# A change to a kernel

A Trainium2 kernel in raw Bass. Each change is traced through the code before it is run; then its result is given, and at the end why.

## The inputs

From the reference program:

~~~python
kernel_name = 'mk_perceiver_d1_seqx_r8_b6b185'
~~~

The reference program's inputs, by name, type and shape:

~~~text
x: float32 [16, 32, 512]
ctx_4096: float32 [16, 512, 512]
L0_xattn_W_lin1: float32 [64, 256]
L0_xattn_b_lin1: float32 [64]
L0_xattn_W_lin2: float32 [64, 256]
L0_xattn_b_lin2: float32 [64]
L0_xattn_W_conv1: float32 [32, 64]
L0_xattn_W_conv2: float32 [64, 64]
L0_xattn_W_conv3: float32 [32, 128]
L0_attn_norm_w: float32 [512]
L0_attn_in_proj_w: float32 [18560, 512]
L0_attn_conv_w: float32 [10240, 4]
L0_attn_conv_b: float32 [10240]
L0_attn_dt_bias: float32 [128]
L0_attn_A_log: float32 [128]
L0_attn_Dp: float32 [128]
L0_attn_gnorm_w: float32 [8192]
L0_attn_out_proj_w: float32 [512, 8192]
L0_ffn_w1q: float32 [1376, 128]
L0_ffn_a1: float32 [2, 512]
L0_ffn_b1: float32 [1376, 2]
L0_ffn_w3q: float32 [1376, 128]
L0_ffn_a3: float32 [2, 512]
L0_ffn_b3: float32 [1376, 2]
L0_ffn_w2q: float32 [512, 344]
L0_ffn_a2: float32 [2, 1376]
L0_ffn_b2: float32 [512, 2]
~~~

## The kernel

This version passes the check below. Parts that the changes do not touch are left out, as marked.

~~~python
from contextlib import ExitStack
import concourse.bass as bass
from concourse import mybir
F32 = mybir.dt.float32
F16 = mybir.dt.float16
I32 = mybir.dt.int32
ALU = mybir.AluOpType
ACT = mybir.ActivationFunctionType
X = mybir.AxisListType.X
B, S, D = 16, 32, 512
N = D
C = S
NT = N // 128
M = 4
K = 10
# ... lines 16 to 18 left out
PTS = 3
SUBS = 15
GROUPS = 12
GP = PTS * SUBS
PADN = GP * GROUPS
NSUB = (N - LEAD) // PTS + 2
GC = 32 * SUBS
RUNS = (0, 0, LEAD), (LEAD + 1, LEAD, N)
EXT = LEAD * K + N + HALF - 1
# ... lines 28 to 33 left out
DT = D // 128
# ... lines 35 to 54 left out
def norm_and_keys(nc, io, scratch):
    with ExitStack() as ctx:
        def sb(name, shape, dt=F32):
            return ctx.enter_context(nc.sbuf_tensor(name, shape, dt))
        used = []
        def sem(name):
            used.append(ctx.enter_context(nc.semaphore(name)))
            return used[-1]
# ... lines 63 to 89 left out
        q_out = sem("q_out")
        q_in = sem("q_in")
# ... lines 92 to 101 left out
        def _(sp):
# ... lines 103 to 106 left out
            sp.dma_start(scratch["q"], ci[:, :]).then_inc(q_out, 16)
            sp.wait_ge(q_out, 16)
            sp.dma_start(qin[:, :, :], scratch["q"].rearrange("(k b) n -> k (b n)", k=3)
                         .rearrange("k (p i) -> p k i", p=128)).then_inc(q_in, 16)
# ... lines 111 to 123 left out
        def _(dve):
# ... lines 125 to 166 left out
            dve.wait_ge(q_in, 16)
# ... lines 168 to 209 left out
            v.tensor_tensor(lo[:, :, :], lo[:, :, :], idx[:, :].unsqueeze(1).to_broadcast([128, 4, P64]),
                            ALU.add).then_inc(keys_ready, 1)
def ranks(nc, io, scratch, rank):
    with ExitStack() as ctx:
        def sb(name, shape, dt=F32):
            return ctx.enter_context(nc.sbuf_tensor(name, shape, dt))
        used = []
        def sem(name):
            used.append(ctx.enter_context(nc.semaphore(name)))
            return used[-1]
# ... lines 220 to 227 left out
        sign = sb("sign", [128, NT, N], F16)
        minus = sb("minus", [128, 1], F16)
# ... lines 230 to 244 left out
        def _(sp):
# ... lines 246 to 248 left out
            with sp.Fori(0, B // 2) as i:
                for k in range(2):
                    sp.wait_ge(diff_ready, i * (2 * M * NT) + (k + 1) * M * NT)
                    for dst, src in ((hall, "hi"), (lall, "lo")):
                        sp.dma_start(dst[:, k, :, :],
                                     scratch[src][:, bass.ds(2 * i + k, 1), :].rearrange("m b n -> (m b) n")
# ... lines 255 to 276 left out
        def _(dve):
# ... lines 278 to 286 left out
            def step(k, at):
                if at(0):
                    b, i = at(0)
                    dve.wait_ge(all_in[k], 32 * i + 32)
                    for m in range(M):
                        for t in range(NT):
                            j = m * NT + t
                            dve.wait_ge(tallied, b * (M * NT) + (j + 1))
                            ins = v.scalar_tensor_tensor(
                                diff[:, j % 4, t * 128:], hall[:, k, m, t * 128:],
                                hcol[:, t, bass.ds(b + m * B, 1)], lall[:, k, m, t * 128:], ALU.subtract, ALU.add)
                            ins.then_inc(diff_ready, 1)
                if at(1):
                    (b, _), k = at(1), (k - 1) % 2
                    dve.wait_ge(sign_used, b * (M * (NT - 1)) + (M + 1) * (NT - 1))
                    v.tensor_copy(cols[:, :, :, bass.ds(b, 1)], pc[:, k, :, 0:M].unsqueeze(3)).then_inc(cols_read, 1)
# ... lines 303 to 311 left out
        def _(act):
# ... lines 313 to 315 left out
            with act.Fori(0, B) as b:
                for m in range(M):
                    for t in range(NT):
# ... lines 319 to 323 left out
                        ins = nc.scalar.activation(sign[:, t, t * 128:], diff[:, j % 4, t * 128:], ACT.Sign,
                                                   bias=lcol[:, t, bass.ds(b + m * B, 1)],
                                                   accum_out=tally[:, bass.ds(b + m * B, 1), t])
# ... lines 327 to 336 left out
def fold_weights(nc, io, layer, O, W):
    with ExitStack() as ctx:
        def sb(name, shape, dt=F32):
            return ctx.enter_context(nc.sbuf_tensor(name + layer, shape, dt))
        used = []
        def sem(name):
            used.append(ctx.enter_context(nc.semaphore(name + "_fw" + layer)))
            return used[-1]
# ... lines 345 to 365 left out
        def _(pe):
# ... lines 367 to 370 left out
            nc.tensor.transpose(pw[:, 2, 0:O], eff[0:O, 0:128], ident[0:O, 0:O])
            nc.tensor.transpose(pw[:, 3, 0:O], eff[0:O, 128:256], ident[0:O, 0:O]).then_inc(turned, 1)
        @block.vector
        def _(dve):
# ... lines 375 to 377 left out
            link(v.tensor_copy(W["bias"][:, :], pw[:, 1, 0:1]))
            link(v.tensor_reduce(W["amax"][:, :], pw[:, 0, 0:256], X, ALU.max, apply_absolute_value=True))
            link(v.tensor_scalar(W["amax"][:, :], W["amax"][:, :], 1e-30, None, ALU.max))
            link(v.reciprocal(inv[:, :], W["amax"][:, :]))
            v.tensor_scalar(eff[:, :], pw[:, 0, 0:256], inv[:, :], None, ALU.mult).then_inc(scaled, 1)
            dve.wait_ge(turned, 1)
            split16(v, link, W["center_hi"][:, 0:O], W["center_lo"][:, 0:O], pw[:, 2, 0:O])
            split16(v, link, W["neigh_hi"][:, 0:O], W["neigh_lo"][:, 0:O], pw[:, 3, 0:O])
# ... lines 386 to 393 left out
def gather_windows(nc, io, scratch, layer, feats, runs, perm, rank):
    with ExitStack() as ctx:
        def sb(name, shape, dt=F32):
            return ctx.enter_context(nc.sbuf_tensor(name + layer, shape, dt))
        used = []
        def sem(name):
            used.append(ctx.enter_context(nc.semaphore(name + "_gw" + layer)))
            return used[-1]
        H2 = EXT // 2
        ident = sb("ident_g", [32, 32])
        rep = sb("rep", [32, 128])
        place = sb("place", [128, EXT], F16)
        fb = sb("fb", [32, 2, N])
        t16 = sb("t16", [128, 2, NT * C], F16)
        l16 = sb("l16", [128, 2, NT * C], F16)
        FX = sb("FX", [128, 2, 2, M * NT * 128], F16)
        onehot = sb("onehot", [128, 2, M * NT, EXT], F16)
        ext = sb("ext", [128, 4, EXT])
        cen = sb("cen", [128, 4, PADN])
# ... lines 413 to 418 stand in the diff
        const_in = sem("const_in")
        zeroed = sem("zeroed")
        fx_zeroed = sem("fx_zeroed")
# ... lines 422 to 425 left out
        fx_ready = sem("fx_ready")
        hot_ready = sem("hot_ready")
        gathered = sem("gathered")
# ... lines 429 to 434 stand in the diff
        block = ctx.enter_context(nc.Block())
        def window_rows(eng, k, n, sem_):
            last = None
            for g0, g1, s0, s1 in ((0, 1, 2, SUBS), (1, GROUPS - 1, 0, SUBS),
                                   (GROUPS - 1, GROUPS, 0, NSUB - SUBS * (GROUPS - 1))):
                base = 44 + n + GP * g0 + PTS * s0
                at = ext[:, k, base:base + 1]
                ctr = cen[:, k, GP * g0 + PTS * s0 + n:GP * g0 + PTS * s0 + n + 1]
                G, U = g1 - g0, s1 - s0
                src = bass.AP(at.tensor, at.offset, [at.ap[0], [GP, G], [1, K], [PTS, U]])
                cbc = bass.AP(ctr.tensor, ctr.offset, [ctr.ap[0], [GP, G], [0, K], [PTS, U]])
                last = eng.tensor_tensor(QT[:, k, g0:g1, n * K:(n + 1) * K, s0:s1], src, cbc, ALU.subtract)
                last.then_inc(sem_, 1)
            U = 2 if n < LEAD - PTS else 1
            at = ext[:, k, K * n:K * n + 1]
            ctr = cen[:, k, n:n + 1]
            src = bass.AP(at.tensor, at.offset, [at.ap[0], [1, K], [K * PTS, U]])
            cbc = bass.AP(ctr.tensor, ctr.offset, [ctr.ap[0], [0, K], [PTS, U]])
            eng.tensor_tensor(QT[:, k, 0, n * K:(n + 1) * K, 0:U], src, cbc, ALU.subtract).then_inc(sem_, 1)
        @block.sync
        def _(sp):
            sp.dma_start(ident[:, :], io["ident"][0:32, 0:32]).then_inc(const_in, 16)
            sp.dma_start(rep[:, :], io["rep"]).then_inc(const_in, 16)
            sp.dma_start(place[:, :], io["place"]).then_inc(const_in, 16)
            def step(k, at):
                if at(0):
                    b, _ = at(0)
                    sp.wait_ge(f_used, b + 1)
                    for s0, n0, n1 in runs:
                        sp.dma_start(fb[:, k % 2, n0:n1], feats[:, bass.ds(b, 1), s0:s0 + n1 - n0]
                                     .rearrange("c b n -> c (b n)")).then_inc(f_in[k % 2], 16)
                if at(3):
                    (b, _), k = at(3), (k - 3) % 4
                    sp.wait_ge(q_v, b * QV + 5 * QV)
                    sp.dma_start(scratch["q16"][bass.ds(b * GROUPS, GROUPS), :, :].rearrange("g p x -> p g x"),
# ... lines 470 to 478 stand in the diff
            nc.gpsimd.memset(cen16[:, :, :], 0.0).then_inc(zeroed, 1)
# ... lines 480 to 486 stand in the diff
            for hl in range(2):
                v.memset(FX[:, hl, :, :].bitcast(F32), 0.0).then_inc(fx_zeroed, 1)
            dve.wait_ge(const_in, 48)
            dve.wait_ge(fx_zeroed, 2)
            dve.sem_inc(l16_ready, 2)
            dve.sem_inc(q_v, 4 * QV)
            def step(k, at):
                if at(0):
# ... lines 495 to 502 left out
                    for hl, src in enumerate((t16, l16)):
                        fx = FX[:, hl, h, 0:1]
                        dst = bass.AP(fx.tensor, fx.offset, [fx.ap[0], [NT * 128 + 1, M], [M, NT * C]])
                        v.tensor_copy(dst, src[:, h, :].unsqueeze(1).to_broadcast([128, M, NT * C]))\
                            .then_inc(fx_ready, 1)
                    for m in range(M):
                        for t in range(NT):
                            v.tensor_scalar(onehot[:, h, m * NT + t, :], place[:, :],
                                            rank[:, bass.ds(b + perm[m] * B, 1), t], None,
                                            ALU.is_equal).then_inc(hot_ready, 1)
                if at(2):
                    (b, i), k = at(2), (k - 2) % 4
# ... lines 515 to 521 stand in the diff
        @block.tensor
        def _(pe):
            pe.wait_ge(const_in, 48)
            pe.sem_inc(f_used, 2)
            pe.sem_inc(gathered, 2)
            def step(k, at):
# ... lines 528 to 537 left out
                if at(1):
# ... lines 539 to 543 left out
                    for e in range(2):
                        for n in range(2 * M * NT):
                            hl, mt = n // (M * NT), n % (M * NT)
                            last = nc.tensor.matmul(pext[:, h, e, 0:H2], FX[:, hl, h, mt * 128:(mt + 1) * 128],
                                                    onehot[:, h, mt, e * H2:(e + 1) * H2],
# ... lines 549 to 552 left out
        def _(act):
            act.sem_inc(cen_ready, 2)
            act.sem_inc(ext_ready, 2)
            act.wait_ge(zeroed, 2)
# ... lines 557 to 563 stand in the diff
                        nc.scalar.activation(cen16[:, k, s0:s0 + n1 - n0], pcen[:, k % 2, n0:n1], ACT.Copy)
                        last = nc.scalar.activation(cen[:, k, s0:s0 + n1 - n0], pcen[:, k % 2, n0:n1], ACT.Copy)
                    last.then_inc(cen_ready, 1)
                if at(1):
                    (b, _), k = at(1), (k - 1) % 4
                    act.wait_ge(gathered, b + 3)
# ... lines 570 to 580 stand in the diff
    BW = 32 * SEG
    PB = 512 // BW
    NBK = -(-SUBS // PB)
    with ExitStack() as ctx:
        def sb(name, shape, dt=F32):
            return ctx.enter_context(nc.sbuf_tensor(name + layer, shape, dt))
        def ps(name, shape):
            return ctx.enter_context(nc.psum_tensor(name + layer, shape, F32))
        used = []
# ... lines 590 to 600 stand in the diff
        E = sb("E", [128, ND, GC])
        Z = sb("Z", [128, ND, SUBS])
# ... lines 603 to 609 stand in the diff
        pH = ps("pH", [128, 2, 512])
        const_in = sem("const_in")
# ... lines 612 to 618 stand in the diff
        max_ready = sem("max_ready")
        exped = sem("exped")
        summed = sem("summed")
        r_ready = sem("r_ready")
        probs = sem("probs")
        turned = sem("turned_p")
        vs_ready = sem("vs_ready")
        mixed = sem("mixed")
# ... lines 627 to 631 left out
        def pack(r, k):
            return r * (U // SL) + k // SL
        def blocks(p, at, width):
            flat = pQ[:, p, :, 0:PB * BW].rearrange("p c (s x) -> p c s x", x=BW)[:, :, :, at:at + width]
            if PB * BW < 512 or SUBS % PB == 0:
                return flat
            return pQ[:, p, :, :].rearrange("p c (s x) -> p (c s) x", x=BW)[:, 0:SUBS, at:at + width]
        def like(tile, width):
            if PB * BW < 512 or SUBS % PB == 0:
                return tile.rearrange("p (c s x) -> p c s x", c=NBK, x=width)
# ... lines 642 to 649 stand in the diff
                    kq = k % 8
                    sp.wait_ge(zeroed, kq // 2 + 1)
                    sp.wait_ge(projected, t + 2)
                    src = scratch["q16"][bass.ds(t, 2), :, :].rearrange("g p x -> p g x")
# ... lines 654 to 685 stand in the diff
                                         start=False, stop=True, skip_group_check=True)
                        last = nc.tensor.matmul(pQ[:, p, u // PB, o:o + BW], qx[u], qm[u],
                                                start=False, stop=True, skip_group_check=True)
                    last.then_inc(projected, 1)
# ... lines 690 to 712 stand in the diff
            steps(pe, step, T, U)
        @block.vector
        def _(dve):
            v = nc.vector
# ... lines 717 to 725 stand in the diff
                if at(1):
                    (t, _), p = at(1), (k - 1) % ND
                    dve.wait_ge(scores_out, t + 3)
                    dve.wait_ge(shifted, t + 1)
# ... lines 730 to 733 left out
                    dve.wait_ge(exped, t + 1 + ND)
                    v.tensor_reduce(Z[:, p, :], E[:, p, :].rearrange("p (s x) -> p s x", x=32), X,
                                    ALU.add).then_inc(summed, 1)
# ... lines 737 to 743 stand in the diff
                    dve.wait_ge(summed, t + 1)
                    v.reciprocal(R[:, p, :], Z[:, p, :]).then_inc(r_ready, 1)
                if at(7) and (k - 7) % SL == SL - 1:
                    (_, r), k6 = at(7), (k - 7) % U
                    q, p = pack(r, k6), k6 // SL % 2
                    dve.wait_ge(copied, q + 3)
                    dve.wait_ge(squared, q + 3)
                    v.tensor_reduce(hmax[:, bass.ds(q * GP, GP)],
                                    Hs[:, p, :].rearrange("p (n j) -> p n j", j=K), X, ALU.max).then_inc(hmax_done, 1)
            steps(dve, step, T, U)
        @block.gpsimd
        def _(pool):
            pool.sem_inc(probs, ND)
            pool.sem_inc(shifted, ND)
            def step(k, at):
                if at(1):
# ... lines 760 to 762 left out
                    nc.gpsimd.tensor_tensor(Dm[:, p, :].rearrange("p (s x) -> p s x", x=32),
                                            Sc[:, p, :].rearrange("p (s x) -> p s x", x=32),
                                            mx[:, p, :].unsqueeze(2).to_broadcast([128, SUBS, 32]),
                                            ALU.subtract).then_inc(shifted, 1)
                if at(4):
                    (t, _), p = at(4), (k - 4) % ND
                    pool.wait_ge(r_ready, t + 1)
                    pool.wait_ge(turned, t + 1 + NA - ND)
                    nc.gpsimd.tensor_tensor(A[:, p, :].rearrange("p (s x) -> p s x", x=32),
                                            E[:, p, :].rearrange("p (s x) -> p s x", x=32),
                                            R[:, p, :].unsqueeze(2).to_broadcast([128, SUBS, 32]),
# ... lines 774 to 776 left out
        def _(act):
            act.sem_inc(vs_ready, 2)
# ... lines 779 to 782 left out
            def step(k, at):
                if at(1):
# ... lines 785 to 787 left out
                    nc.scalar.activation(like(Sc[:, (k - 1) % ND, :], 32), blocks(p, 0, 32), ACT.Copy)\
                        .then_inc(scores_out, 1)
                if at(1):
# ... lines 791 to 802 stand in the diff
                if at(3):
                    (t, _), p = at(3), (k - 3) % ND
                    act.wait_ge(shifted, t + 1 + ND)
                    act.wait_ge(probs, t + 1)
                    nc.scalar.activation(E[:, p, :], Dm[:, p, :], ACT.Exp, scale=32.0 ** -0.5).then_inc(exped, 1)
                if at(7) and (k - 7) % SL == SL - 1:
                    (_, r), k6 = at(7), (k - 7) % U
                    q, p = pack(r, k6), k6 // SL % 2
                    act.wait_ge(copied, q + 3)
                    act.wait_ge(squared, q + 1)
                    nc.scalar.activation(junk[:, p, :], Hs[:, p, :], ACT.Square,
                                         accum_out=stat[:, 1, bass.ds(q, 1)]).then_inc(squared, 1)
            steps(act, step, T, U)
def instance_norm(nc, io, scratch, layer, O, W, hmax, stat, dst):
    SL = 128 // O
    PK = GROUPS // SL
    with ExitStack() as ctx:
        def sb(name, shape, dt=F32):
            return ctx.enter_context(nc.sbuf_tensor(name + layer, shape, dt))
        used = []
        def sem(name):
            used.append(ctx.enter_context(nc.semaphore(name + "_in" + layer)))
            return used[-1]
        merge = sb("merge", [128, 128])
        part = sb("part", [128, 2, B])
# ... lines 828 to 845 left out
        def _(pe):
            pe.wait_ge(merge_in, 16)
            pe.wait_ge(part_ready, 1)
            nc.tensor.matmul(pm[:, 0:2 * B], merge[:, :], part[:, :, :].rearrange("p a b -> p (a b)"),
# ... lines 850 to 855 left out
        def _(dve):
            v = nc.vector
            link = chain(dve, v_chain)
            amax, bias = W["amax"][:, :], W["bias"][:, :]
            v.tensor_reduce(part[:, :, :], stat[:, :, :].rearrange("p a (b g) -> p a b g", g=PK), X, ALU.add)\
# ... lines 861 to 863 left out
            link(v.tensor_scalar(tot[:, :, :], pm[:, 0:2 * B].rearrange("p (a b) -> p a b", a=2), 1.0 / (N * K), None,
# ... lines 865 to 872 left out
            for b in range(B):
                y = hmax[:, b * PK * GP:(b + 1) * PK * GP]
# ... lines 875 to 877 left out
        def _(sp):
            sp.dma_start(merge[:, :], io["merge" + layer]).then_inc(merge_in, 16)
            sp.wait_ge(y_ready, 1)
            for sl in range(SL):
                sp.dma_start(dst.rearrange("c b (q l x) -> c (b q) l x", l=SL, x=GP)[:, :, sl, :],
                             hmax[sl * O:(sl + 1) * O, :].rearrange("p (q x) -> p q x", x=GP)).then_inc(stored, 16)
            sp.wait_ge(stored, 16 * SL)
def join_features(nc, io, scratch):
    with ExitStack() as ctx:
        def sb(name, shape, dt=F32):
            return ctx.enter_context(nc.sbuf_tensor(name, shape, dt))
        used = []
        def sem(name):
            used.append(ctx.enter_context(nc.semaphore(name)))
            return used[-1]
# ... lines 893 to 959 left out
def cross_attention(nc, io, scratch):
    with ExitStack() as ctx:
        def sb(name, shape, dt=F32):
            return ctx.enter_context(nc.sbuf_tensor(name, shape, dt))
# ... lines 964 to 967 left out
        for layer, O, feats, runs, perm, dst in (
                ("1", C, f0, ((0, 0, N),), (2, 0, 3, 1), scratch["f1"]),
                ("2", 2 * C, scratch["f1"], RUNS, (1, 3, 0, 2), scratch["f2"])):
            with ExitStack() as lctx:
                def lsb(name, shape, dt=F32):
                    return lctx.enter_context(nc.sbuf_tensor(name + layer, shape, dt))
                W = {n: lsb(n, [128, O], F16) for n in ("neigh_hi", "neigh_lo", "center_hi", "center_lo")}
                W["amax"] = lsb("amax", [128, 1])
                W["bias"] = lsb("bias", [128, 1])
                hmax = lsb("hmax", [128, B * PADN * O // 128])
                stat = lsb("stat", [128, 2, B * GROUPS * O // 128])
                fold_weights(nc, io, layer, O, W)
                gather_windows(nc, io, scratch, layer, feats, runs, perm, rank)
                window_attention(nc, io, scratch, layer, O, W, hmax, stat)
                instance_norm(nc, io, scratch, layer, O, W, hmax, stat, dst)
        join_features(nc, io, scratch)
def row_norm(nc, v, link, act_sqrt, src, dst, st, mv, tmp):
    for t in range(TT):
        link(v.bn_stats(st[:, t, :], src[:, t, :]))
# ... lines 987 to 990 left out
    for t in range(TT):
        link(v.tensor_scalar(dst[:, t, :], src[:, t, :], mv[:, t, 0:1], rstd[:, t:t + 1],
                             ALU.subtract, ALU.mult))
def mamba_prepare(nc, io, scratch, P):
    with ExitStack() as ctx:
        def sb(name, shape, dt=F32):
            return ctx.enter_context(nc.sbuf_tensor(name, shape, dt))
        used = []
        def sem(name):
            used.append(ctx.enter_context(nc.semaphore(name)))
            return used[-1]
# ... lines 1002 to 1015 left out
        sp_ = sb("sp", [128, 6, TOK])
# ... lines 1017 to 1047 left out
        def _(sp):
            sp.dma_start(x1[:, :, :], scratch["x1"].rearrange("(t p) d -> p t d", p=128)).then_inc(x_in, 16)
            for dst, src in ((P["conv"][:, :], io["conv"]), (ident[:, :], io["ident"]), (later[:, :], io["later"]), (upto[:, :], io["upto"]),
                             (nw[:, :], io["norm_w"]), (wdt[:, :, :], io["in_proj"][2 * CT_ + 2 * GR]),
                             (hp[:, :], io["head_par"])):
                sp.dma_start(dst, src).then_inc(w_in, 16)
# ... lines 1054 to 1075 left out
        def _(dve):
# ... lines 1077 to 1115 left out
            for q in range(TT):
                if q >= 2:
                    dve.wait_ge(seg_ready, 8 * (q - 1))
                v.tensor_tensor(R[:, q % 2, :, :], atok[:, q, :].unsqueeze(2).to_broadcast([128, HEADS, S]),
                                upto[:, :].unsqueeze(1).to_broadcast([128, HEADS, S]), ALU.mult).then_inc(r_ready, 1)
# ... lines 1121 to 1147 left out
def conv_taps(v, dve, out, padded, par, tile, c_done, count):
    cw = [par[:, bass.ds(tile * 5 + i, 1)] for i in range(5)]
# ... lines 1150 to 1153 left out
def mamba_states(nc, io, scratch, P):
    with ExitStack() as ctx:
        def sb(name, shape, dt=F32):
            return ctx.enter_context(nc.sbuf_tensor(name, shape, dt))
        used = []
        def sem(name):
            used.append(ctx.enter_context(nc.semaphore(name)))
            return used[-1]
        NB = 2 * GR
        W = sb("W_s", [128, 2, DT, 128])
# ... lines 1164 to 1169 left out
        c_in = sem("c_in_s")
# ... lines 1171 to 1181 left out
        def _(sp):
            sp.dma_start(causal[:, :], io["causal"]).then_inc(c_in, 16)
            def step(k, at):
                if at(0):
                    t, r = at(0)
                    sp.wait_ge(projected, t + 1)
                    sp.dma_start(W[:, k, :, :], io["in_proj"][bass.ds(t + 2 * CT_, 1), :, :, :]
# ... lines 1189 to 1212 left out
        def _(act):
# ... lines 1214 to 1216 left out
            def step(k, at):
                if at(0):
# ... lines 1219 to 1221 left out
                    nc.scalar.activation(XP[:, k, :, TAPS - 1:], pp[:, k, :].rearrange("p (b s) -> p b s", b=B),
                                         ACT.Copy).then_inc(padded, 1)
# ... lines 1224 to 1230 left out
        def _(dve):
# ... lines 1232 to 1242 left out
            dve.wait_ge(c_in, 16)
# ... lines 1244 to 1248 left out
def mamba_mix(nc, io, scratch, P):
    T, U = CT_, TPG
    with ExitStack() as ctx:
        def sb(name, shape, dt=F32):
            return ctx.enter_context(nc.sbuf_tensor(name, shape, dt))
# ... lines 1254 to 1256 left out
        def sem(name):
            used.append(ctx.enter_context(nc.semaphore(name)))
            return used[-1]
# ... lines 1260 to 1286 left out
        const_in = sem("const_in_m")
# ... lines 1288 to 1304 left out
        mixed = sem("mixed_m")
# ... lines 1306 to 1328 left out
        def _(sp):
            sp.dma_start(ident[:, :], io["ident"]).then_inc(const_in, 16)
            sp.dma_start(chan[:, :, :], io["chan"]).then_inc(const_in, 16)
            def step(k, at):
# ... lines 1333 to 1339 left out
                if at(4):
                    (t, _), k3 = at(4), (k - 4) % U
                    sp.wait_ge(wo_split, t + 1)
                    sp.dma_start(Wo[:, k3 % 2, :], io["out_proj"][bass.ds(t, 1), :, :]
                                 .rearrange("a p o -> (a p) o")).then_inc(o_in[k3 % 2], 16)
            steps(sp, step, T, U)
        @block.tensor
        def _(pe):
            pe.sem_inc(gate_mm, 4)
            pe.sem_inc(hid_mm, 4)
            pe.sem_inc(mixed, 2)
            pe.sem_inc(out_mm, 2)
            pe.wait_ge(const_in, 32)
# ... lines 1353 to 1359 left out
            def step(k, at):
# ... lines 1361 to 1399 left out
                if at(2):
# ... lines 1401 to 1409 left out
                    last.then_inc(mixed, 1)
            steps(pe, after_split(step), T, U)
        @block.scalar
        def _(act):
# ... lines 1414 to 1419 left out
            act.wait_ge(const_in, 32)
            for d in range(DT):
                nc.scalar.activation(h16[:, 0, d, :], P["hT"][:, d, :], ACT.Copy).then_inc(h_high, 1)
            def step(k, at):
# ... lines 1424 to 1428 left out
                if at(3):
                    (t, r), k3 = at(3), (k - 3) % U
                    act.wait_ge(out_mm, t + 1)
                    act.wait_ge(o_in[k3 % 2], loads(k3, r))
# ... lines 1433 to 1435 left out
                    nc.scalar.activation(yw[:, k3 % 2, 0, :], yg[:, k3 % 2, :], ACT.Copy,
                                         scale=chan[:, 1, bass.ds(t, 1)]).then_inc(yw_high, 1)
                    act.wait_ge(sq_summed, t + 1)
                    nc.scalar.activation(sq[:, k3 % 2, :], yg[:, k3 % 2, :], ACT.Square).then_inc(sq_ready, 1)
# ... lines 1440 to 1443 left out
                if at(0):
# ... lines 1445 to 1447 left out
                    nc.scalar.activation(XP[:, k % 2, :, TAPS - 1:], pX[:, :].rearrange("p (b s) -> p b s", b=B),
                                         ACT.Copy, scale=2.0 ** -10).then_inc(padded, 1)
# ... lines 1450 to 1464 left out
        def _(dve):
# ... lines 1466 to 1478 left out
            dve.wait_ge(const_in, 32)
# ... lines 1480 to 1484 left out
            def step(k, at):
                if at(3):
                    (t, r), k3 = at(3), (k - 3) % U
                    dve.wait_ge(mixed, t + 3)
# ... lines 1489 to 1495 left out
                    v.tensor_tensor(yg[:, k3 % 2, :], y[:, k3 % 2, :], sg[:, k3 % 4, :], ALU.mult).then_inc(yg_ready, 1)
# ... lines 1497 to 1520 left out
                if at(1):
                    (t, r), k1 = at(1), (k - 1) % U
                    dve.wait_ge(hid_turned, t + 1)
                    dve.wait_ge(mixed, t + 1)
# ... lines 1525 to 1528 left out
                if at(3):
                    (t, r), k3 = at(3), (k - 3) % U
                    dve.wait_ge(yw_high, t + 3)
                    v.scalar_tensor_tensor(yw[:, k3 % 2, 1, :], yg[:, k3 % 2, :], chan[:, 1, bass.ds(t, 1)],
                                           yw[:, k3 % 2, 0, :], ALU.mult, ALU.subtract).then_inc(yw_ready, 1)
                    dve.wait_ge(wo_high, t + 1)
                    v.scalar_tensor_tensor(Wo16[:, k3 % 2, 1, :], Wo[:, k3 % 2, :], 2.0 ** 10,
                                           Wo16[:, k3 % 2, 0, :], ALU.mult, ALU.subtract).then_inc(wo_split, 1)
# ... lines 1537 to 1542 left out
            def split_step(k, at):
                if at(1):
                    (t, _), k1 = at(1), (k - 1) % U
                    for i, raw in ((0, Wg), (1, Wh)):
                        dve.wait_ge(w_high, t * 2 + i + 1)
                        v.scalar_tensor_tensor(W16[:, i, k1 % 4, 1, :, :], raw[:, k1 % 2, :, :], 2.0 ** 10,
                                               W16[:, i, k1 % 4, 0, :, :], ALU.mult, ALU.subtract).then_inc(w_split, 1)
# ... lines 1550 to 1552 left out
        def _(pool):
# ... lines 1554 to 1556 left out
            def step(k, at):
                if at(1):
                    (t, r), k1 = at(1), (k - 1) % U
                    pool.wait_ge(mixed, t + 1)
                    for h in range(2):
                        nc.gpsimd.tensor_tensor(
                            MT[:, k1 % 2, h, :, :].rearrange("p q (b i) -> p q b i", b=4),
                            P["cb"][:, bass.ds(r, 1), :, :].rearrange("p g q (b i) -> p (g q) b i", b=4),
                            P["decay"][:, :, bass.ds(t * 2 + h, 1), :].to_broadcast([128, TT, 4, S]),
                            ALU.mult).then_inc(mt_ready, 1)
                if at(3):
                    (t, r), k3 = at(3), (k - 3) % U
                    pool.wait_ge(sq_ready, t + 3)
                    if k3 == 0:
                        if not (isinstance(r, int) and r == 0):
                            pool.wait_ge(ssq_mm, r)
                        nc.gpsimd.tensor_tensor(sqsum[:, 0, :], sq[:, 0, :], zero[:, :].to_broadcast([128, TOK]),
                                                ALU.add).then_inc(sq_summed, 1)
                    else:
                        pool.wait_ge(sq_summed, t + 2)
                        nc.gpsimd.tensor_tensor(sqsum[:, k3 % 2, :], sqsum[:, 1 - k3 % 2, :], sq[:, k3 % 2, :],
                                                ALU.add).then_inc(sq_summed, 1)
            steps(pool, after_split(step), T, U)
def feed_forward(nc, io, scratch, P, out):
    with ExitStack() as ctx:
        def sb(name, shape, dt=F32):
            return ctx.enter_context(nc.sbuf_tensor(name, shape, dt))
        used = []
        def sem(name):
            used.append(ctx.enter_context(nc.semaphore(name)))
            return used[-1]
# ... lines 1588 to 1592 left out
        W16 = sb("W16_f", [128, 2, 2, FFH], F16)
        w2 = sb("w2_f", [FP, FR, D])
        W2 = sb("W2_f", [FP, 2, FR, D], F16)
        a13 = sb("a13", [128, DT, LR])
        b13 = sb("b13_f", [LR, FFH])
        bh = sb("bh_f", [LR, FFH], F16)
        B16 = sb("B16_f", [LR, FFH], F16)
        rows = sb("rows_f", [LR, 4])
        a2 = sb("a2_f", [FP, HT, 2])
        A2 = sb("A2_f", [FP, HT, 4], F16)
# ... lines 1603 to 1610 left out
        X16 = sb("X16_f", [128, 2, TOK], F16)
        lh = sb("lh_f", [LR, 2, TOK])
        L16 = sb("L16_f", [LR, TOK], F16)
# ... lines 1614 to 1616 left out
        u16 = sb("u16_f", [FP, 2, 2, TOK], F16)
        uf = sb("uf_f", [FP, FR, TOK])
        uf16 = sb("uf16_f", [FP, 2, FR, TOK], F16)
# ... lines 1620 to 1681 left out
        def _(act):
            act.wait_ge(w_in, 32)
            nc.scalar.activation(W16[:, 0, 0, :], w13[:, 0, :], ACT.Copy, scale=UP).then_inc(w_high, 1)
            nc.scalar.activation(W16[:, 1, 0, :], w13[:, 1, :], ACT.Copy, scale=UP).then_inc(w_high, 1)
            act.wait_ge(b_in, 32)
            nc.scalar.activation(bh[:, :], b13[:, :], ACT.Copy, scale=UP).then_inc(b_high, 1)
# ... lines 1688 to 1690 left out
            nc.scalar.activation(A2[:, :, 0:2], a2[:, :, :], ACT.Copy, scale=UP).then_inc(w2_high, 1)
            nc.scalar.activation(W2[:, 0, :, :], w2[:, :, :], ACT.Copy, scale=UP).then_inc(w2_high, 1)
            act.wait_ge(xf_ready, 1)
            nc.scalar.activation(X16[:, 0, :], xf[:, :], ACT.Copy).then_inc(x_high, 1)
            for n in range(HT):
# ... lines 1696 to 1702 left out
                nc.scalar.activation(u16[:, n % 2, 0, :], u_of(n), ACT.Copy).then_inc(u_high, 1)
                if n % 4 == 3 and n >= 4:
                    act.wait_ge(uf_ready, 3 * (n // 4))
                    nc.scalar.activation(uf16[:, 0, n // 4 - 1, :], uf[:, n // 4 - 1, :], ACT.Copy).then_inc(uf_high, 1)
            act.wait_ge(uf_ready, 3 * FR)
            nc.scalar.activation(uf16[:, 0, FR - 1, :], uf[:, FR - 1, :], ACT.Copy).then_inc(uf_high, 1)
# ... lines 1709 to 1838 left out
        def sb(name, shape):
            return ctx.enter_context(nc.sbuf_tensor(name, shape, F32))
# ... lines 1841 to 1853 left out
def constants():
# ... lines 1855 to 1860 left out
    lead = np.minimum(e % K, e // K + LEAD)
    place = np.where(e < LEAD * K, lead, np.minimum(e - LEAD * K, N - 1))
# ... lines 1863 to 1869 left out
    for layer, O in (("1", C), ("2", 2 * C)):
        c["merge" + layer] = (tok[:, None] % O == tok[None, :] % O).astype(np.float32)
# ... lines 1872 to 1874 left out
    c["maskL"] = np.array([[1024.0 * (i % 32 // K == n) for i in range(128)] for n in range(PTS)], np.float16)
    c["maskR"] = np.tile(np.array([-1024.0 * (x // K != n) for n in range(PTS)], np.float16), (1, SUBS))
    return c
def kernel(**inputs):
# ... lines 1879 to 1912 left out
    io = {k: nc.dram_tensor("in_" + k, v.shape, mybir.dt.from_np(v.dtype), kind="ExternalInput").ap()
          for k, v in arrays.items()}
    out = nc.dram_tensor("out_0_dram", (B, S, D), F32, kind="ExternalOutput").ap()
    def dram(name, shape, dt=F32):
        return nc.dram_tensor("scratch_" + name, shape, dt).ap()
# ... lines 1918 to 1923 stand in the diff
    return r.results[0]["out_0_dram"]
~~~

## The check

Each version is built for the chip and then run in the instruction-level simulator with its race detector on. The run must end, and the outputs must be finite and agree with the reference within bounds. A version can fail by a data race, a semaphore race, a deadlock, NaN or inf, wrong values, a read of memory that it has not written, or a refusal by the build. The simulator fills memory that was never written with NaN and refuses most reads of bytes that still belong to an earlier tile.

## Change 1, to the kernel above

~~~diff
--- before.py
+++ after.py
@@ -413,6 +413,7 @@
         cen16 = sb("cen16", [128, 4, PADN], F16)
         qt = sb("QT", [128, 4, GROUPS * GC], F16)
         QT = qt[:, :, :].rearrange("p b (g x s) -> p b g x s", g=GROUPS, x=32)
+        qs = sb("QS", [128, 2, GROUPS, SUBS, 32], F16)
         ptok = ctx.enter_context(nc.psum_tensor("ptok" + layer, [128, 2, 512], F32))
         pcen = ctx.enter_context(nc.psum_tensor("pcen" + layer, [128, 2, 512], F32))
         pext = ctx.enter_context(nc.psum_tensor("pext" + layer, [128, 2, 2, 512], F32))
@@ -429,6 +430,7 @@
         ext_ready = sem("ext_ready")
         cen_ready = sem("cen_ready")
         q_v = sem("q_v")
+        q_turned = sem("q_turned")
         q_out = [sem(f"q_out{k}") for k in range(4)]
         QV = 12
         ctx.callback(clear, nc, used)
@@ -470,9 +472,12 @@
                                  QT[:, k, :, :, :].rearrange("p g x s -> p g (x s)")).then_inc(q_out[k], 16)
                     sp.dma_start(scratch["c16"][bass.ds(b * GROUPS, GROUPS), :, :].rearrange("g p x -> p g x"),
                                  cen16[:, k, :].rearrange("p (g x) -> p g x", g=GROUPS)).then_inc(q_out[k], 16)
+                    sp.wait_ge(q_turned, b + 1)
+                    sp.dma_start(scratch["r16"][bass.ds(b * GROUPS, GROUPS), :, :].rearrange("g p x -> p g x"),
+                                 qs[:, k % 2, :, :, :].rearrange("p g s x -> p g (s x)")).then_inc(q_out[k], 16)
             steps(sp, step, B, 4)
             for k in range(4):
-                sp.wait_ge(q_out[k], 32 * (B // 4) + 32)
+                sp.wait_ge(q_out[k], 48 * (B // 4) + 48)
         @block.gpsimd
         def _(pool):
             nc.gpsimd.memset(cen[:, :, :], 0.0).then_inc(zeroed, 1)
@@ -480,7 +485,7 @@
             nc.gpsimd.memset(qt[:, :, :].bitcast(F32), 0.0).then_inc(zeroed, 1)
             pool.wait_ge(zeroed, 3)
             for k in range(4):
-                pool.sem_inc(q_out[k], 32)
+                pool.sem_inc(q_out[k], 48)
         @block.vector
         def _(dve):
             v = nc.vector
@@ -515,7 +520,7 @@
                     dve.wait_ge(zeroed, 3)
                     dve.wait_ge(ext_ready, b + 3)
                     dve.wait_ge(cen_ready, b + 3)
-                    dve.wait_ge(q_out[k], i * 32 + 32)
+                    dve.wait_ge(q_out[k], i * 48 + 48)
                     for n in range(PTS):
                         window_rows(v, k, n, q_v)
             steps(dve, step, B, 4)
@@ -557,7 +562,7 @@
             def step(k, at):
                 if at(0):
                     b, i = at(0)
-                    act.wait_ge(q_out[k], i * 32 + 32)
+                    act.wait_ge(q_out[k], i * 48 + 48)
                     act.wait_ge(q_v, b * QV + QV)
                     act.wait_ge(f_used, b + 3)
                     for s0, n0, n1 in RUNS:
@@ -570,11 +575,18 @@
                     act.wait_ge(q_v, b * QV + QV)
                     nc.scalar.activation(ext[:, k, :].rearrange("p (e x) -> p e x", e=2), pext[:, k % 2, :, 0:H2],
                                          ACT.Copy).then_inc(ext_ready, 1)
+                if at(3):
+                    (b, i), k = at(3), (k - 3) % 4
+                    act.wait_ge(q_v, b * QV + 5 * QV)
+                    act.wait_ge(q_out[(k + 2) % 4], (i + k // 2) * 48)
+                    nc.scalar.activation(qs[:, k % 2, :, :, :], QT[:, k, :, :, :].rearrange("p g x s -> p g s x"),
+                                         ACT.Copy).then_inc(q_turned, 1)
             steps(act, step, B, 4)
 def window_attention(nc, io, scratch, layer, O, W, hmax, stat):
     T = B * GROUPS
     SL = 128 // O
-    U = 4 * SL
+    U = 48
+    RV = 4 * SL
     ND = 4
     NA = 2 * SL
     SEG = 1 + O // 32
@@ -590,11 +602,11 @@
         def sem(name):
             used.append(ctx.enter_context(nc.semaphore(name + "_wa" + layer)))
             return used[-1]
-        maskL = sb("maskL", [PTS, 128], F16)
-        maskR = sb("maskR", [PTS, GC], F16)
+        maskL = sb("maskL", [128, 128], F16)
+        maskR = sb("maskR", [128, GC], F16)
         QX = sb("QX", [128, 8, 4 * GC], F16)
         QM = sb("QM", [128, 8, SEG, GC], F16)
-        CT = sb("CT", [128, U, GP], F16)
+        CT = sb("CT", [128, RV, GP], F16)
         Sc = sb("Sc", [128, ND, GC])
         mx = sb("mx", [128, ND, SUBS])
         Dm = sb("Dm", [128, ND, GC])
@@ -603,7 +615,7 @@
         R = sb("R", [128, ND, SUBS])
         A = sb("Ap", [128, ND, GC])
         AT = sb("AT", [128, NA, GC])
-        Vs = sb("Vs", [128, U, SUBS * O])
+        Vs = sb("Vs", [128, RV, SUBS * O])
         Hs = sb("Hs", [128, 2, SUBS * PTS * K])
         junk = sb("junk", [128, 2, SUBS * PTS * K])
         pQ = ps("pQ", [128, 2, NBK, 512])
@@ -612,7 +624,7 @@
         zeroed = sem("zeroed")
         wide_ready = sem("wide_ready")
         q_in = [sem(f"q_in{k}") for k in range(4)]
-        c_in = [sem(f"c_in{k}") for k in range(U // 2)]
+        c_in = [sem(f"c_in{k}") for k in range(RV // 2)]
         scores_out = sem("scores_out")
         shifted = sem("shifted")
         projected = sem("projected")
@@ -642,8 +654,9 @@
             return tile.rearrange("p (s x) -> p s x", x=width)
         @block.sync
         def _(sp):
-            sp.dma_start(maskL[:, :], io["maskL"]).then_inc(const_in, 16)
-            sp.dma_start(maskR[:, :], io["maskR"]).then_inc(const_in, 16)
+            for c in range(NBK):
+                sp.dma_start(maskL[32 * c:32 * c + PTS, :], io["maskL"]).then_inc(const_in, 16)
+                sp.dma_start(maskR[32 * c:32 * c + PTS, :], io["maskR"]).then_inc(const_in, 16)
             def step(k, at):
                 if at(0) and k % 2 == 0:
                     t, _ = at(0)
@@ -654,32 +667,35 @@
                     for h in range(4):
                         sp.dma_start(QX[32 * h:32 * h + 32, kq:kq + 2, h * GC:(h + 1) * GC],
                                      src[32 * h:32 * h + 32, :, :]).then_inc(q_in[kq // 2], 16)
-                    sp.dma_start(QM[:, kq:kq + 2, 0, :], src).then_inc(q_in[kq // 2], 16)
+                    sp.dma_start(QM[:, kq:kq + 2, 0, :], scratch["r16"][bass.ds(t, 2), :, :]
+                                 .rearrange("g p x -> p g x")).then_inc(q_in[kq // 2], 16)
                 if at(2) and k % 2 == 0:
                     (t, r), k = at(2), (k - 2) % U
                     sp.wait_ge(mixed, pack(r, k + 1) + 1)
+                    k = k % RV
                     sp.dma_start(CT[:, k:k + 2, :], scratch["c16"][bass.ds(t, 2), :, :]
                                  .rearrange("g p x -> p g x")).then_inc(c_in[k // 2], 16)
             steps(sp, step, T, U)
         @block.tensor
         def _(pe):
             pe.sem_inc(projected, 8)
-            pe.sem_inc(mixed, U // SL)
-            pe.wait_ge(const_in, 32)
+            pe.sem_inc(mixed, RV // SL)
+            pe.wait_ge(const_in, 32 * NBK)
             pe.wait_ge(wide_ready, SEG - 1)
             def step(k, at):
                 if at(0):
                     t, r = at(0)
                     p, kq = k % 2, k % 8
                     qx = [QX[:, kq, :].rearrange("p (c s) -> p c s", s=SUBS)[:, :, u] for u in range(SUBS)]
-                    qm = [QM[:, kq, :, :].rearrange("p c (x s) -> p c x s", s=SUBS)[:, :, :, u] for u in range(SUBS)]
+                    qm = [QM[:, kq, :, 32 * u:32 * u + 32] for u in range(SUBS)]
                     pe.wait_ge(q_in[kq // 2], (r * (U // 8) + k // 8) * 80 + 80)
                     pe.wait_ge(scores_out, t + 1)
                     pe.wait_ge(vs_ready, t + 1)
                     for c in range(NBK):
                         n = min(PB, SUBS - c * PB)
                         nc.tensor.matmul(pQ[:, p, c, 0:n * BW].rearrange("p (s x) -> p s x", x=BW)[:, :, 0:32],
-                                         maskL[:, :], maskR[:, 0:32 * n], start=True, stop=True)
+                                         maskL[32 * c:32 * c + PTS, :], maskR[32 * c:32 * c + PTS, 0:32 * n],
+                                         start=True, stop=True)
                     for u in range(SUBS):
                         o = (u % PB) * BW
                         nc.tensor.matmul(pQ[:, p, u // PB, o + 32:o + BW], qx[u], W["neigh_lo"][:, 0:O],
@@ -690,23 +706,26 @@
                 if at(6) and (k - 6) % SL == SL - 1:
                     t, r = at(6)
                     k3 = (k - 6) % U
-                    q, p, first = pack(r, k3), k3 // SL % 2, k3 - SL + 1
+                    q, p, ring, first = pack(r, k3), k3 // SL % 2, k3 // RV, (k3 - SL + 1) % RV
                     pe.wait_ge(copied, q + 1)
-                    for c in range(first // 2, k3 // 2 + 1):
-                        pe.wait_ge(c_in[c], r * 16 + 16)
+                    for c in range(first // 2, (first + SL - 1) // 2 + 1):
+                        pe.wait_ge(c_in[c], (r * (U // RV) + ring) * 16 + 16)
+                    strips = [(slot, half) for slot in range(SL) for half in range(O // 32)]
                     for a, part in enumerate((W["center_hi"], W["center_lo"])):
-                        for slot in range(SL):
-                            out = pH[slot * O:(slot + 1) * O, p, 0:GC].rearrange("p (s x) -> p s x", x=32)[:, :, 0:PTS * K]\
+                        for slot, half in strips:
+                            at0 = slot * O + 32 * half
+                            out = pH[at0:at0 + 32, p, 0:GC].rearrange("p (s x) -> p s x", x=32)[:, :, 0:PTS * K]\
                                 .rearrange("p s (n j) -> p s n j", n=PTS)
                             ctr = CT[:, first + slot, :].rearrange("p (s n) -> p s n", n=PTS).unsqueeze(3)\
                                 .to_broadcast([128, SUBS, PTS, K])
-                            nc.tensor.matmul(out, part[:, 0:O], ctr, start=a == 0, stop=False)
+                            nc.tensor.matmul(out, part[:, 32 * half:32 * half + 32], ctr, start=a == 0, stop=False)
                     pe.wait_ge(vs_ready, t + 3)
                     pe.wait_ge(turned, t + 1 + NA)
                     for u in range(SUBS):
-                        for slot in range(SL):
-                            last = nc.tensor.matmul(pH[slot * O:(slot + 1) * O, p, 32 * u:32 * u + PTS * K],
-                                                    Vs[:, first + slot, u * O:(u + 1) * O],
+                        for slot, half in strips:
+                            at0 = slot * O + 32 * half
+                            last = nc.tensor.matmul(pH[at0:at0 + 32, p, 32 * u:32 * u + PTS * K],
+                                                    Vs[:, first + slot, u * O + 32 * half:u * O + 32 * half + 32],
                                                     AT[:, (first + slot) % NA, 32 * u:32 * u + PTS * K],
                                                     start=False, stop=u == SUBS - 1)
                     last.then_inc(mixed, 1)
@@ -717,9 +736,9 @@
             for k in range(0, 8, 2):
                 v.memset(QX[:, k:k + 2, :].bitcast(F32), 0.0).then_inc(zeroed, 1)
             for c in range(1, SEG):
-                v.tensor_copy(QM[:, :, c, :].rearrange("p k (x s) -> p k x s", s=SUBS),
-                              W["neigh_hi"][:, 32 * c - 32:32 * c].unsqueeze(1).unsqueeze(3)
-                              .to_broadcast([128, 8, 32, SUBS])).then_inc(wide_ready, 1)
+                v.tensor_copy(QM[:, :, c, :].rearrange("p k (s x) -> p k s x", x=32),
+                              W["neigh_hi"][:, 32 * c - 32:32 * c].unsqueeze(1).unsqueeze(2)
+                              .to_broadcast([128, 8, SUBS, 32])).then_inc(wide_ready, 1)
             dve.sem_inc(turned, NA)
             dve.sem_inc(hmax_done, 2)
             def step(k, at):
@@ -737,7 +756,7 @@
                 if at(5):
                     (t, r), k5 = at(5), (k - 5) % U
                     dve.wait_ge(probs, t + 1 + ND)
-                    dve.wait_ge(mixed, pack(r, k5) + (U - NA) // SL + 1)
+                    dve.wait_ge(mixed, pack(r, k5) + (RV - NA) // SL + 1)
                     v.transpose(AT[:, k5 % NA, :], A[:, k5 % ND, :]).then_inc(turned, 1)
                 if at(4):
                     (t, _), p = at(4), (k - 4) % ND
@@ -791,12 +810,12 @@
                     (t, r), p, kv = at(1), (k - 1) % 2, (k - 1) % U
                     act.wait_ge(projected, t + 1 + 8)
                     act.wait_ge(mixed, pack(r, kv) + 1)
-                    nc.scalar.activation(like(Vs[:, kv, :], O), blocks(p, 32, O), ACT.Copy).then_inc(vs_ready, 1)
+                    nc.scalar.activation(like(Vs[:, kv % RV, :], O), blocks(p, 32, O), ACT.Copy).then_inc(vs_ready, 1)
                 if at(7) and (k - 7) % SL == SL - 1:
                     (t, r), k6 = at(7), (k - 7) % U
                     q, p = pack(r, k6), k6 // SL % 2
                     rows = pH[:, p, 0:GC].rearrange("p (s x) -> p s x", x=32)[:, :, 0:PTS * K]
-                    act.wait_ge(mixed, q + 1 + U // SL)
+                    act.wait_ge(mixed, q + 1 + RV // SL)
                     act.wait_ge(hmax_done, q + 1)
                     nc.scalar.activation(Hs[:, p, :].rearrange("p (s x) -> p s x", x=PTS * K), rows, ACT.Copy,
                                          accum_out=stat[:, 0, bass.ds(q, 1)]).then_inc(copied, 1)
@@ -1918,6 +1937,7 @@
     scratch = {"q": dram("q", (48, N), I32), "f0": dram("f0", (B * C, N)),
                "hi": dram("hi", (M, B, N)), "lo": dram("lo", (M, B, N))}
     scratch.update({"q16": dram("q16", (B * GROUPS, 128, GC), F16), "c16": dram("c16", (B * GROUPS, 128, GP), F16),
+                    "r16": dram("r16", (B * GROUPS, 128, GC), F16),
                     "f1": dram("f1", (C, B, PADN)), "f2": dram("f2", (2 * C, B, PADN)), "x1": dram("x1", (B * S, D))})
     program(nc, io, scratch, out)
     r = run(nc, [{"in_" + k: v for k, v in arrays.items()}], core_ids=[0])
~~~

### Trace

1. The hunks in order.
- gather_windows adds `qs` [128, 2, 12, 15, 32] F16 and semaphore `q_turned`.
- Its SP stage 3 gains a third DMA per batch (qs to r16). The `q_out` units go from 32 to 48 in the SP tail, Pool, DVE and Act.
- Act gains a stage 3 that turns QT[k] into qs[k % 2].
- window_attention sets U = 48 and RV = 4 * SL. CT, Vs and `c_in` are sized by RV.
- The masks are loaded at partitions 32c. QM is laid out (s x) and loaded from r16.
- The PE mask matmuls use row 32c, the pH matmuls are cut into 32-wide strips, and several `mixed` waits use RV.
- DRAM scratch r16 is added.

2. Space. LEAD is in a left-out line. `U = 2 if n < LEAD - PTS`, base 44 and the RUNS fit LEAD 5, which puts EXT near 566. The gather_windows tiles then come to about 127.6 KB per partition before and 150.6 KB after (qs is 2*12*15*32*2 = 23040 bytes). Layer 2's hmax adds 17280 bytes, and rank and W add a few KB. That is well under about 208 KiB. In window_attention, CT and Vs keep their old sizes because RV equals the old U.

3. `q_out` totals. Pool gives 48, and each batch gives three DMAs of 16. A slot serves 4 batches, so the end value is 48 + 192 = 240 and SP waits 48*4 + 48 = 240. DVE for batch b (slot k, i = b//4) waits i*48 + 48, which is the completion of batch b-4. For b = 4 that is 96, as required.

4. Is QT[k] safe from DVE while Act reads it? DVE's batch b+4 needs all three DMAs of batch b. The third is issued only after `sp.wait_ge(q_turned, b + 1)`, so Act's read is finished by then. Act reads after `q_v >= b*QV + 5*QV`. The initial 48 plus 12 per batch gives (b+5)*12 once batch b is done, so the read is ordered after the writes.

5. Can the new wait pair deadlock? Act step j stage 0 waits for batch j-4 to be stored. SP stores it at its step j-1, after q_turned j-3, which Act gave at its own step j-1. The order is acyclic.

6. Is qs[k % 2] free when Act writes it for batch b? Its previous user is batch b-2, in slot (k+2)%4. For k = 2, 3 that batch has round i, and its stores complete at 48 + 48*(i+1) = 48*(i+2). For k = 0, 1 it has round i-1, complete at 48*(i+1). The general need is (i + k//2 + 1)*48. The code waits `(i + k // 2) * 48`, one batch short.

7. Does another wait on Act cover the missing batch? First trips: b = 2 runs at Act step 5 and its own wait is q_out[0] >= 48, met by Pool alone. Act step 4 stage 0 had already waited `q_out[0] >= 1*48 + 48` = 96, which is batch 0 complete. Middle trip: b = 8 runs at step 11, and step 10 stage 0 (batch 10, slot 2, i = 2) waited q_out[2] >= 144, which is batch 6 complete. In steady state, stage 0 of step j-1 covers batch j-5 = b-2.

8. Last trips. Stage 0 exists only for batches 0 to 15. b = 13 runs at step 16, and step 15 waited q_out[3] >= 192, which is batch 11, so it is covered. b = 14 runs at step 17, and step 16 has no stage 0. Its own wait is q_out[0] >= (3+1)*48 = 192, reached when batch 8 is stored. Batch 12 brings the slot to 240. b = 15 likewise waits q_out[1] >= 192 while batch 13 completes at 240.

9. Could `q_v` close it? DVE's batch 14 waits q_out[2] >= 192 (batch 10), ext_ready 17 and cen_ready 17. Batch 15 waits on batch 11. None follows batch 12's store. The feature loads for batch 15 precede SP's stage 3 of batch 12 in its step 15, so their arrival says nothing about that store either. The Trainium skill's DMA page says completion comes only with the full semaphore increment. The DMA from qs[0] to r16 for batch 12 and Act's write of qs[0] for batch 14 are therefore unordered. The body of `steps` is left out, but the round values other waits use fit i = b//4 and a drain without stage 0.

10. Remaining places. The act copy has [12, 15, 32] free dims with strides 480, 1, 15, in SBUF on both sides, so it is legal. r16 holds (s x), the layout read by `QM[:, kq, :, 32 * u:32 * u + 32]`. The neigh_hi broadcast to [128, 8, 15, 32] matches it.

11. Unroll of 48. T = 192 gives 4 rounds, and 48 divides by 8, ND, NA and RV (16 or 8). The q_in wait (r*6 + k//8)*80 + 80 matches five DMAs per pair. The c_in wait (r*(U//RV) + ring)*16 + 16 matches one DMA per ring turn. pack gives 12 or 24 per round, so parity holds. Reuse of CT needs mixed 4 + pack - 4 + 1 = pack + 1, as written. AT needs pack + 3, and (RV - NA)//SL + 1 = 3.

12. PE operands. NBK is 2 for O = 32 and 3 for O = 64, so the masks start at partitions 0, 32 and 64 and const_in reaches 32*NBK. Each mask matmul writes its own bank c, so different row tiles do not share a bank. The pH strips at 0, 32, 64 and 96 sit in separate quadrants, each with its own start, and the accumulation bits are per bank and quadrant. Nothing fails here.

13. Weighing. The layout and ring changes hold together. The one fault is the qs reuse wait, one batch short. It is hidden in steady state and exposed in the drain for batches 14 and 15, first in layer 1's gather. No printed line orders the two accesses on any schedule. The forecast is a data race on qs between the r16 store and Act's copy.

Verdict before the run: it fails with a data race (chance of passing: 10 in 100).

### Result

The version read memory that it had not written, or went out of bounds.

~~~text
RuntimeError: Attempt to read data for sbuf tensor QS1 (id: 68) accessed memory that's uninitialized
~~~

## Trying a fix

The message reports a read of unwritten bytes in `QS1`, the layer-1 `qs`. Its only reader is SP's store to `r16`. In Act's `step`, stage 1 rebinds the argument by `(k - 1) % 4`, then the added stage 3 subtracts 3 more, a shift of 4. At step 3, for batch 0, `k` goes 3, 2, 3, so Act turns `QT[3]` into `qs[1]`. SP rebinds only once, gets slot 0 and reads unwritten `qs[0]`; `q_turned` was still raised. The added `(k - 3) % 4` set this off. Stage 1 must leave `k` alone; its own name `k1` also serves drain steps without stage 1. Trace steps 6 to 9 found a second fault in the same block: the reuse wait needs `(i + k // 2 + 1) * 48`.

~~~diff
--- before.py
+++ after.py
@@ -571,13 +571,13 @@
                     last.then_inc(cen_ready, 1)
                 if at(1):
-                    (b, _), k = at(1), (k - 1) % 4
+                    (b, _), k1 = at(1), (k - 1) % 4
                     act.wait_ge(gathered, b + 3)
                     act.wait_ge(q_v, b * QV + QV)
-                    nc.scalar.activation(ext[:, k, :].rearrange("p (e x) -> p e x", e=2), pext[:, k % 2, :, 0:H2],
+                    nc.scalar.activation(ext[:, k1, :].rearrange("p (e x) -> p e x", e=2), pext[:, k1 % 2, :, 0:H2],
                                          ACT.Copy).then_inc(ext_ready, 1)
                 if at(3):
                     (b, i), k = at(3), (k - 3) % 4
                     act.wait_ge(q_v, b * QV + 5 * QV)
-                    act.wait_ge(q_out[(k + 2) % 4], (i + k // 2) * 48)
+                    act.wait_ge(q_out[(k + 2) % 4], (i + k // 2 + 1) * 48)
                     nc.scalar.activation(qs[:, k % 2, :, :, :], QT[:, k, :, :, :].rearrange("p g x s -> p g s x"),
                                          ACT.Copy).then_inc(q_turned, 1)
~~~

Act and SP now choose the same slot for a batch at every step, so `qs[k % 2]` is written before its store. The higher wait counts all three stores of batch b-2: 48 for batches 0 and 1, 240 for 14 and 15. SP issues those stores one step before they are needed, so no cycle arises. The first failure stopped the run early, so the strips, the ring counts and the 48-step unroll are untested; that is the main risk. Chance of passing: 79 in 100.

The patched version passed the check.

The run confirms the renamed stage-1 slot and the higher reuse wait together; neither was tested alone, and the patched version was not run on a chip. The patch cures the fault and gives up no part of the change. The forecast's "one step before they are needed" is false: Act needs batch b-2's stores at its step b+3, and SP issues them at its step b+1, two steps before. For batches 0 and 1 there is no batch b-2, and the 48 counted there is Pool's initial increment.

## Why change 1 failed

The rule comes from Python: `step` has one local `k`, so a later `if at(...)` block starts from whatever an earlier block assigned. Before the change, stage 1 was the last block of Act's `step`, so its rebinding reached no other use.

The second fault has its own rule: a compute engine may rewrite a ring slot only once it is ordered after the completion of its previous user's stores, as a wait for their full count orders it. The new wait supplies that count.

A chip would be harmed too: by the code, the store would put whatever qs[0] held into `r16`, which QM is loaded from. A chip was not run.

The trace in hindsight. Step 1 wrote that Act "turns QT[k] into qs[k % 2]", and steps 4, 6 and 7 took k as batch b's slot, without evaluating `(k - 3) % 4` after stage 1's assignment in the same function.

Step 7's trip for b = 2 shows the miss. At step 5 the original k is 1, stage 1 makes it 0, and stage 3 makes it 1. The wait is therefore on `q_out[3]` for 0, not on `q_out[0]` for 48. Step 8 has the same miss for b = 13: stage 1 still runs at step 16, so stage 3 gets k = 0 and Act writes `qs[0]`, which batch 12's store reads. The wait for batch 11 does not cover that store.

Step 4 argues about the wrong slot while stage 1 is active. Act then reads the slot of batch b+3, which holds zeros or batch b-1's windows. Its conclusion that no race with DVE arises still stands: DVE's batch b+3 waits for `ext_ready` b+6, which Act gives only in its next step. Step 13's claim that the reuse wait is the one fault is false.

The late reuse wait of steps 6 to 9 is a separate fault, and no run showed it alone. For batches 14 and 15 stage 1 is absent, so k is right there, and batch 14 waits for 192 where batch 12's stores complete at 240. This rests on the body of `steps`, which is left out; that its drain runs without the earlier stages is inferred from how it is used.

To carry over. When a stage is added after another in one `step(k, at)` function, check whether an earlier stage rebinds `k`, and compute the slot for the first trip where both stages run, on the producer and on the consumer.
